# Start-up path of the metaformer kernel reworked: split zeroing semaphores, separate bias loads, pad rows issued from the scalar engine, and an earlier slot for the convolved channels in the fill

A Trainium2 kernel in raw Bass, reviewed for correctness before it was run.

## The reference

~~~python
import numpy as np
import jax
import jax.numpy as jnp
def _softmax(x, axis=-1):
    return jax.nn.softmax(x, axis=axis)
def _gelu(x):
    return jax.nn.gelu(x, approximate=True)
def _silu(x):
    return jax.nn.silu(x)
def _sigmoid(x):
    return jax.nn.sigmoid(x)
def _layernorm(x, axis=-1, eps=1e-05):
    m = jnp.mean(x, axis=axis, keepdims=True)
    v = jnp.var(x, axis=axis, keepdims=True)
    return (x - m) / jnp.sqrt(v + eps)
def _scatter_add(tgt, idx, src, axis=0):
    return tgt.at[idx].add(src)
def _segment_sum(src, seg, n):
    return jax.ops.segment_sum(src, seg, n)
kernel_name = 'mk_metaformer_d1_conv_nchw96_r2_35d614'
def setup_inputs(seed: int=0):
    np.random.seed(seed)
    _w = jnp.asarray
    def _rec_inputs():
        import jax
        import jax.numpy as jnp
        _gk = jax.random.key(seed)
        x = -0.0002221 + 1 * jax.random.normal(jax.random.fold_in(_gk, 1), (4, 48, 128, 128), jnp.float32)
        return x
    x = _rec_inputs()
    def _L0_conv_setup():
        import jax, jax.numpy as jnp
        import numpy as np
        DN = ('NCHW', 'OIHW', 'NCHW')
        def _conv(x, w, padding):
            return jax.lax.conv_general_dilated(x, w, (1, 1), padding, dimension_numbers=DN)
        key = jax.random.key(seed)
        k0, k1, k2, k3, k4 = jax.random.split(key, 5)
        B, C, H, W = (4, 48, 128, 128)
        hidden = int(C * 2.66)
        dc = C // 4
        x = jax.random.normal(k0, (B, C, H, W), jnp.float32)
        w_pc = jax.random.normal(k1, (dc, dc, 3, 3), jnp.float32) * 0.05
        w_in = jax.random.normal(k2, (2 * hidden, C, 1, 1), jnp.float32) * 0.05
        fft_w = jnp.ones((2 * hidden, 1, 1, 8, 5), jnp.float32) + 0.05 * jax.random.normal(k3, (2 * hidden, 1, 1, 8, 5), jnp.float32)
        w_out = jax.random.normal(k4, (C, hidden, 1, 1), jnp.float32) * 0.05
        return {'x': x, 'w_pc': w_pc, 'w_in': w_in, 'fft_w': fft_w, 'w_out': w_out}
    _L0_conv_all = _L0_conv_setup()
    _L0_conv_in = {k: v for k, v in _L0_conv_all.items() if k in ('w_pc', 'w_in', 'fft_w', 'w_out')}
    del _L0_conv_all
    def _L0_ffn_setup():
        import jax, jax.numpy as jnp
        import numpy as np
        def _float_quantize(x, exp_bits, man_bits):
            bias = 2 ** (exp_bits - 1) - 1
            _, e = jnp.frexp(x)
            e = e - 1
            e = jnp.maximum(e, 1 - bias)
            scale = jnp.exp2((e - man_bits).astype(x.dtype))
            q = jnp.round(x / scale) * scale
            max_val = jnp.asarray((2.0 - 2.0 ** (-man_bits)) * 2.0 ** bias, x.dtype)
            q = jnp.where(jnp.abs(q) > max_val, jnp.sign(q) * jnp.inf, q)
            return jnp.where(x == 0, jnp.zeros_like(x), q)
        EXP_MUL, MAN_MUL = (5, 2)
        EXP_ACC, MAN_ACC = (5, 10)
        q_mul = lambda x: _float_quantize(x, EXP_MUL, MAN_MUL)
        q_acc = lambda x: _float_quantize(x, EXP_ACC, MAN_ACC)
        def _qlinear(x, W, b):
            y = q_acc(jnp.einsum('bsk,nk->bsn', q_mul(x), q_mul(W)))
            return q_acc(y + q_mul(b))
        key = jax.random.key(seed)
        ks = jax.random.split(key, 5)
        n_embd, hidden = (48, 4 * 48)
        B, S = (16, 2048)
        s_in = 1.0 / np.sqrt(n_embd)
        s_h = 1.0 / np.sqrt(hidden)
        return {'x': jax.random.normal(ks[0], (B, S, n_embd), jnp.float32), 'W1': jax.random.normal(ks[1], (hidden, n_embd), jnp.float32) * s_in, 'b1': jax.random.normal(ks[2], (hidden,), jnp.float32) * s_in, 'W2': jax.random.normal(ks[3], (n_embd, hidden), jnp.float32) * s_h, 'b2': jax.random.normal(ks[4], (n_embd,), jnp.float32) * s_h}
    _L0_ffn_all = _L0_ffn_setup()
    _L0_ffn_in = {k: v for k, v in _L0_ffn_all.items() if k in ('W1', 'b1', 'W2', 'b2')}
    del _L0_ffn_all
    return {'x': x, 'L0_conv_w_pc': _L0_conv_in['w_pc'], 'L0_conv_w_in': _L0_conv_in['w_in'], 'L0_conv_fft_w': _L0_conv_in['fft_w'], 'L0_conv_w_out': _L0_conv_in['w_out'], 'L0_ffn_W1': _L0_ffn_in['W1'], 'L0_ffn_b1': _L0_ffn_in['b1'], 'L0_ffn_W2': _L0_ffn_in['W2'], 'L0_ffn_b2': _L0_ffn_in['b2']}
def reference(x, L0_conv_w_pc, L0_conv_w_in, L0_conv_fft_w, L0_conv_w_out, L0_ffn_W1, L0_ffn_b1, L0_ffn_W2, L0_ffn_b2):
    import jax
    import jax.numpy as jnp
    def _L0_conv_ref(x, w_pc, w_in, fft_w, w_out):
        import jax, jax.numpy as jnp
        import numpy as np
        DN = ('NCHW', 'OIHW', 'NCHW')
        def _conv(x, w, padding):
            return jax.lax.conv_general_dilated(x, w, (1, 1), padding, dimension_numbers=DN)
        P = 8
        dc = w_pc.shape[0]
        x1 = _conv(x[:, :dc], w_pc, 'SAME')
        x = jnp.concatenate([x1, x[:, dc:]], axis=1)
        x = _conv(x, w_in, 'VALID')
        B, C, H, W = x.shape
        xp = x.reshape(B, C, H // P, P, W // P, P).transpose(0, 1, 2, 4, 3, 5)
        xf = jnp.fft.rfft2(xp) * fft_w
        xp = jnp.fft.irfft2(xf, s=(P, P))
        x = xp.transpose(0, 1, 2, 4, 3, 5).reshape(B, C, H, W)
        a, b = jnp.split(x, 2, axis=1)
        x = jax.nn.gelu(a, approximate=False) * b
        return _conv(x, w_out, 'VALID')
    def _L0_ffn_ref(x, W1, b1, W2, b2):
        import jax, jax.numpy as jnp
        import numpy as np
        def _float_quantize(x, exp_bits, man_bits):
            bias = 2 ** (exp_bits - 1) - 1
            _, e = jnp.frexp(x)
            e = e - 1
            e = jnp.maximum(e, 1 - bias)
            scale = jnp.exp2((e - man_bits).astype(x.dtype))
            q = jnp.round(x / scale) * scale
            max_val = jnp.asarray((2.0 - 2.0 ** (-man_bits)) * 2.0 ** bias, x.dtype)
            q = jnp.where(jnp.abs(q) > max_val, jnp.sign(q) * jnp.inf, q)
            return jnp.where(x == 0, jnp.zeros_like(x), q)
        EXP_MUL, MAN_MUL = (5, 2)
        EXP_ACC, MAN_ACC = (5, 10)
        q_mul = lambda x: _float_quantize(x, EXP_MUL, MAN_MUL)
        q_acc = lambda x: _float_quantize(x, EXP_ACC, MAN_ACC)
        def _qlinear(x, W, b):
            y = q_acc(jnp.einsum('bsk,nk->bsn', q_mul(x), q_mul(W)))
            return q_acc(y + q_mul(b))
        h = jax.nn.relu(_qlinear(x, W1, b1))
        y = _qlinear(h, W2, b2)
        return y
    def _gn(v, G=32, eps=1e-05):
        B_, C_, H_, W_ = v.shape
        g = v.reshape(B_, G, C_ // G, H_, W_)
        m = jnp.mean(g, axis=(2, 3, 4), keepdims=True)
        s = jnp.var(g, axis=(2, 3, 4), keepdims=True)
        return ((g - m) / jnp.sqrt(s + eps)).reshape(v.shape)
    def _ln_c(v, eps=1e-06):
        m = jnp.mean(v, axis=1, keepdims=True)
        s = jnp.var(v, axis=1, keepdims=True)
        return (v - m) / jnp.sqrt(s + eps)
    def _ln_t(v, eps=1e-05):
        m = jnp.mean(v, axis=-1, keepdims=True)
        s = jnp.var(v, axis=-1, keepdims=True)
        return (v - m) / jnp.sqrt(s + eps)
    def _to_tokens(v):
        B_, C_, H_, W_ = v.shape
        return v.reshape(B_, C_, H_ * W_).transpose(0, 2, 1)
    def _from_tokens(t, like):
        B_, C_, H_, W_ = like.shape
        return t.transpose(0, 2, 1).reshape(B_, C_, H_, W_)
    x = x + _L0_conv_ref(_ln_c(x), L0_conv_w_pc, L0_conv_w_in, L0_conv_fft_w, L0_conv_w_out)
    t = _to_tokens(x)
    t = t + _L0_ffn_ref(_ln_t(t), L0_ffn_W1, L0_ffn_b1, L0_ffn_W2, L0_ffn_b2)
    x = _from_tokens(t, x)
    return x
_drawn_inputs = setup_inputs
def setup_inputs(seed=0):
    import zlib
    import numpy as np
    out = dict(_drawn_inputs(seed))
    spreads = {}
    factors = {'L0_conv_fft_w': 3.627}
    for name, (base, spread) in spreads.items():
        noise = np.random.default_rng([zlib.crc32(name.encode()), seed]).standard_normal(out[name].shape)
        drawn = base * np.exp(spread * noise) if base else spread * noise
        out[name] = jnp.asarray(drawn.astype(out[name].dtype))
    for name, factor in factors.items():
        out[name] = (out[name] * factor).astype(out[name].dtype)
    return out
~~~

## The kernel before

This version passed the check below.

Parts that the change does not touch are left out, as marked.

~~~python
from contextlib import ExitStack
import numpy as np
import concourse.bass as bass
from concourse import mybir
F32 = mybir.dt.float32
F16 = mybir.dt.float16
F8 = mybir.dt.float8e5
ALU = mybir.AluOpType
ACT = mybir.ActivationFunctionType
AX_X = mybir.AxisListType.X
BATCH, CH, H, W = 4, 48, 128, 128
CC = CH // 4
HID2 = 2 * int(CH * 2.66)
HID = HID2 // 2
FF = 4 * CH
PATCH = 8
NF = PATCH * PATCH
PX = 128
TW = 2 * PATCH
PAIRS = W // TW
BAND = PATCH * W
SPI = H // (2 * PATCH)
STEPS = BATCH * SPI
HALF = 64
SPAN = HALF + CH
PW = W + 2
PR = H + 2
PLANE = BATCH * PR * PW
SROW = 2 * PATCH
CG = SROW // 2
SCALE = 1024.0
FSCALE = 0.125
REST = CH - CC
KC = CH + CC
KSPAN = HALF + KC
KP = 2 * 3 * CC
# ... lines 37 to 64 left out
def metaformer_kernel(nc, x, w_pc, w_in, fft_w, w_out, w1, b1, w2, b2, fwd_d, inv_d, sel_d, eye_d, out):
    with ExitStack() as ctx:
        def sb(name, shape, dt=F32):
            return ctx.enter_context(nc.sbuf_tensor(name, shape, dt))
        def sem(name):
            return ctx.enter_context(nc.semaphore(name))
# ... lines 71 to 77 left out
        raw_w1 = sb("raw_w1", [96, 2, CH])
        raw_w2 = sb("raw_w2", [CH, FF])
        raw_pc = sb("raw_pc", [KP, 3, CC])
        raw_b = sb("raw_b", [128, 3])
        b8 = sb("b8", [128, 3], F8)
        bq = sb("bq", [128, 3])
        win32 = sb("win32", [KC, HID2])
        win = sb("win", [128, 2, HID2], F16)
        wt32 = sb("wt32", [40, HID2])
        freq_w = sb("freq_w", [2 * NF, 2, HID2])
        wout = sb("wout", [HID, HALF])
        pc32 = sb("pc32", [KP, 3, CC])
        wpc = sb("wpc", [KP, 3, 32], F16)
        l1 = sb("l1", [128, 3, 128], F8)
        l2 = sb("l2", [128, 3, 128], F8)
        neg_half = sb("neg_half", [128, 2 * PAIRS])
        zero_row = sb("zero_row", [96, PW], F16)
        xin = sb("xin", [128, 2, BAND])
        xord = sb("xord", [128, BAND])
        xres = sb("xres", [128, 2, BAND])
        xpix = sb("xpix", [128, PAIRS, 128])
        xcen = sb("xcen", [128, 2, 2 * PAIRS, REST])
# ... lines 100 to 102 left out
        rm_t = sb("rm_t", [32, 128])
        zpix = sb("zpix", [128, 2, PAIRS, 128])
        cx = sb("cx", [CC * CG, 2 * W])
        crm = sb("crm", [CC * CG, 2, 2 * W])
        cz = sb("cz", [CC * CG, 2 * W])
        cz16 = sb("cz16", [CC * CG, 2, 2, PW], F16)
        taps = sb("taps", [KP, SROW * PW], F16)
        convs = sb("convs", [128, 4, PX])
        zh = sb("zh", [128, PAIRS, 128], F16)
# ... lines 112 to 119 left out
        st2 = sb("st2", [128, 8, 2 * PAIRS])
        qpix = sb("qpix", [128, PAIRS, 128])
        q8 = sb("q8", [SPAN, PAIRS, PX], F8)
        hid16 = sb("hid16", [128, 6, 512], F16)
        hid8 = sb("hid8", [128, 6, 512], F8)
        y16 = sb("y16", [SPAN, PAIRS, PX], F16)
        ob = sb("ob", [SPAN, BAND])
        bank = [ctx.enter_context(nc.psum_tensor(f"misc{i}", [128, 512], F32)) for i in range(4)]
        mixp = [ctx.enter_context(nc.psum_tensor(f"mixp{i}", [128, 512], F32)) for i in range(2)]
        inva = ctx.enter_context(nc.psum_tensor("inva", [128, 512], F32))
        invb = ctx.enter_context(nc.psum_tensor("invb", [128, 512], F32))
        rm_d = nc.dram_tensor("rm_scratch", [2, 2, SROW, W], F32).ap()
        cz_d = nc.dram_tensor("cz_scratch", [2, CC, BATCH * PR, PW], F16).ap()
        eye_in = sem("eye_in")
        const_in = sem("const_in")
        x_in = [sem(f"x_in{p}") for p in range(2)]
        xres_in = [sem(f"xres_in{p}") for p in range(2)]
        cx_in = sem("cx_in")
        rm_out = sem("rm_out")
        rm_in = sem("rm_in")
        pads_out = sem("pads_out")
        cz_out = sem("cz_out")
        col_in = sem("col_in")
        out_stored = sem("out_stored")
        wT = sem("wT")
        xT_done = sem("xT_done")
        stream_done = sem("stream_done")
        conv_done = sem("conv_done")
# ... lines 148 to 156 left out
        xord_ready = sem("xord_ready")
        xpix_ready = sem("xpix_ready")
        convs_ready = sem("convs_ready")
        conv_read = sem("conv_read")
        hi_ready = sem("hi_ready")
        gelu_ready = sem("gelu_ready")
        rmT_ready = sem("rmT_ready")
        tpix_ready = sem("tpix_ready")
        q8_ready = sem("q8_ready")
        hid16_ready = sem("hid16_ready")
        hid8_ready = sem("hid8_ready")
        y16_ready = sem("y16_ready")
        x_zeroed = sem("x_zeroed")
        zeroed = sem("zeroed")
        set_dve = sem("set_dve")
        wT_out = sem("wT_out")
        set_done = sem("set_done")
        sum1 = sem("sum1")
        mean1 = sem("mean1")
        stat1 = sem("stat1")
        mr_ready = sem("mr_ready")
        lo_ready = sem("lo_ready")
        gmix_ready = sem("gmix_ready")
        h_ready = sem("h_ready")
        tch_ready = sem("tch_ready")
        sum2 = sem("sum2")
# ... lines 183 to 194 left out
        chi = sem("chi")
        cz_ready = sem("cz_ready")
        tsq_ready = sem("tsq_ready")
        pow2 = sem("pow2")
# ... lines 199 to 202 left out
        def upto(count, most=None):
            if not isinstance(count, int):
                return count
            return max(count if most is None else min(count, most), 0)
        FIRST, LAST = 8, STEPS - 4
        TOTAL = STEPS + 6
        UNROLL = 4
        def live(t, behind):
            u, c = t
            return (not isinstance(u, int)) or 0 <= c - behind < STEPS
        def at(t, behind):
            u, c = t
            return c - behind if isinstance(u, int) else UNROLL * u + (c - behind)
        def nth(t, behind):
            u, c = t
            return (c - behind) // 2 if isinstance(u, int) else UNROLL // 2 * u + (c - behind) // 2
        def ring(t, behind, size=2):
            return (t[1] - behind) % size
        def run(eng, step, setup=None, first=None):
            for t in range(FIRST):
                if t == first:
                    setup()
                step((0, t))
            with eng.Fori(0, (LAST - FIRST) // UNROLL) as u:
                for c in range(UNROLL):
                    step((u, FIRST + c))
# ... lines 229 to 240 left out
        def _(sp):
            def load_x(t, behind):
                n = at(t, behind)
                for j in range(2):
                    sp.dma_start(xin[HALF * j:HALF * j + CH, ring(t, behind), :],
                                 xv[image(n), n % SPI, j]).then_inc(x_in[ring(t, behind)], 16)
            def load_cx(t, behind):
                n = at(t, behind)
                sp.dma_start(cx[:], x_rows[image(n), n % SPI, 0:CC]).then_inc(cx_in, 16)
            def load_res(t, behind):
                n = at(t, behind)
                for j in range(2):
                    sp.dma_start(xres[HALF * j:HALF * j + CH, ring(t, behind), :],
                                 xv[image(n), n % SPI, j]).then_inc(xres_in[ring(t, behind)], 16)
            sp.dma_start(eye[:], eye_d).then_inc(eye_in, 16)
            sp.wait_ge(x_zeroed, 1)
            load_x((0, 0), 0)
            load_cx((0, 0), 0)
            load_x((0, 0), -1)
            sp.dma_start(raw_fft[:], fft_w.rearrange("(g p) a b u v -> p g (a b u v)", g=2)).then_inc(const_in, 16)
            w_in_rows = w_in.rearrange("(g p) c a b -> p g (c a b)", g=2)
            sp.dma_start(raw_in[:, :, 0:CC], w_in_rows[:, :, 0:CC]).then_inc(const_in, 16)
            sp.dma_start(raw_in[:, :, CC:KC], w_in_rows).then_inc(const_in, 16)
            sp.dma_start(raw_out[:], w_out.rearrange("o c a b -> o (c a b)")).then_inc(const_in, 16)
            sp.dma_start(raw_w1[:], w1.rearrange("(g p) c -> p g c", g=2)).then_inc(const_in, 16)
            sp.dma_start(raw_w2[:], w2).then_inc(const_in, 16)
            for dst, src in ((sel, sel_d), (fwd, fwd_d), (inv, inv_d)):
                sp.dma_start(dst[:], src).then_inc(const_in, 16)
            def setup():
                sp.wait_ge(zeroed, 1)
                with nc.allow_non_contiguous_dma(reason="small weights, once"):
                    for part in range(2):
                        for dx in range(3):
                            sp.dma_start(raw_pc[part * 3 * CC:(part + 1) * 3 * CC, dx, :],
                                         w_pc[:, :, :, dx].rearrange("o i dy -> (i dy) o")).then_inc(const_in, 16)
                    sp.dma_start(raw_b[:, 0:1], b1[0:128].rearrange("(p o) -> p o", o=1)).then_inc(const_in, 16)
                    for j in range(2):
                        sp.dma_start(raw_b[HALF * j:HALF * j + HALF, 1:2],
                                     b1[128:FF].rearrange("(p o) -> p o", o=1)).then_inc(const_in, 16)
                        sp.dma_start(raw_b[HALF * j:HALF * j + CH, 2:3],
                                     b2.rearrange("(p o) -> p o", o=1)).then_inc(const_in, 16)
            def pads():
                for part in range(2):
                    for r in (0, PR - 1):
                        images = cz_d[part].rearrange("c (b r) w -> c b r w", b=BATCH)
                        sp.dma_start(images[:, :, r, :], zero_row[0:CC, :].unsqueeze(1).to_broadcast([CC, BATCH, PW]))\
                          .then_inc(pads_out, 16)
            def rows_out(t):
                a = at(t, 0)
                sp.wait_ge(rmT_ready, upto(a + 1))
                for kind in range(2):
                    for j in range(2):
                        q = (kind * 2 + j) * PAIRS
                        dst = rm_d[ring(t, 0), kind, j * PATCH:(j + 1) * PATCH]
                        sp.dma_start(dst.rearrange("r (i w) -> i r w", w=TW),
                                     rm_t[q:q + PAIRS, :].rearrange("i (r w) -> i r w", w=TW))\
                          .then_inc(rm_out, 16)
            def rows_in(t):
                a = at(t, 0)
                sp.wait_ge(rm_out, upto(64 * (a + 1)))
                sp.wait_ge(csub, upto(a))
                sp.sem_inc(sp_held, 1)
                for kind in range(2):
                    src = rm_d[ring(t, 0), kind].rearrange("(g q) w -> g (q w)", g=CG)
                    sp.dma_start(crm[:, kind, :], src.unsqueeze(0).to_broadcast([CC, CG, 2 * W]))\
                      .then_inc(rm_in, 16)
            def step(t):
                a, n, m, k, l = (at(t, d) for d in (0, 3, 4, 5, 6))
                early = isinstance(t[0], int) and t[1] < 2
                if live(t, -1) and not (isinstance(t[0], int) and t[1] == 0):
                    sp.wait_ge(xord_ready, upto(a))
                    sp.sem_inc(sp_held, 1)
                    load_x(t, -1)
                if live(t, 3):
                    sp.wait_ge(tch_ready, upto(2 * (n - 1)))
                    sp.sem_inc(sp_held, 1)
                    load_res(t, 3)
                if early:
                    if a == 0:
                        setup()
                    rows_out(t)
                if live(t, 0) and not (isinstance(a, int) and a == 0):
                    sp.wait_ge(cmul, upto(a))
                    sp.sem_inc(sp_held, 1)
                    load_cx(t, 0)
                if early:
                    rows_in(t)
                    if a == 0:
                        pads()
                if live(t, 1):
                    sp.wait_ge(cz_ready, upto(a))
                    sp.sem_inc(sp_held, 1)
                    for part in range(2):
                        dst = cz_d[part, :, bass.ds(rows16(at(t, 1)) + 1, SROW), :]
                        sp.dma_start(dst.rearrange("c (g q) w -> c g (q w)", g=CG),
                                     cz16[:, part].rearrange("p q w -> p (q w)")).then_inc(cz_out, 16)
                if live(t, 2):
                    c = at(t, 2)
                    if isinstance(c, int) and c == 0:
                        sp.wait_ge(pads_out, 16 * 4)
                    sp.wait_ge(cz_out, upto(32 * (c + 2), 32 * STEPS))
                    sp.sem_inc(sp_held, 1)
                    sp.wait_ge(stream_done, upto(c))
                    sp.sem_inc(sp_held, 1)
                    src = bass.AP(cz_d.tensor, rows16(c) * PW, [[PLANE, 2 * CC], [PW, 3], [1, SROW * PW]])
                    sp.dma_start(taps[:], src).then_inc(col_in, 16)
                if live(t, 6):
                    sp.wait_ge(out_ready, upto(l + 1))
                    sp.sem_inc(sp_held, 1)
                    for j in range(2):
                        sp.dma_start(ov[image(l), l % SPI, j], ob[HALF * j:HALF * j + CH, :])\
                          .then_inc(out_stored, 16)
                if live(t, 0) and not early:
                    rows_out(t)
                    rows_in(t)
            run(sp, step)
            sp.wait_ge(out_stored, 32 * STEPS)
            sp.wait_ge(cz_out, 32 * STEPS)
            sp.wait_ge(rm_out, 64 * STEPS)
        @block.tensor
        def _(pe):
            def setup():
                pe.wait_ge(const_in, 16 * (9 + 6 + 5))
                for g in range(2):
                    pe.transpose(inva[0:KC, g * HID:(g + 1) * HID], raw_in[:, g, :], eye[0:HID, 0:HID])
                    pe.transpose(inva[0:40, HID2 + g * HID:HID2 + (g + 1) * HID], raw_fft[:, g, :], eye[0:HID, 0:HID])
                pe.transpose(invb[0:HID, 0:CH], raw_out[:], eye[0:CH, 0:CH])
                for g in range(2):
                    pe.transpose(invb[0:CH, 64 + g * 96:64 + (g + 1) * 96], raw_w1[:, g, :], eye[0:96, 0:96])
                pe.transpose(mixp[0][0:128, 0:CH], raw_w2[:, 0:128], eye[0:CH, 0:CH])
                pe.transpose(mixp[0][0:64, 64:64 + CH], raw_w2[:, 128:FF], eye[0:CH, 0:CH]).then_inc(wT, 1)
                pe.wait_ge(wT_out, 1)
                pe.matmul(mixp[1][:, 0:HID2], sel[:], wt32[:], start=True, stop=True).then_inc(wT, 1)
            def mix(t, s):
                n = at(t, 3)
# ... lines 376 to 378 left out
                for e in range(2):
                    for zpart, wpart in ((zh, 0), (zl, 0), (zh, 1), (zl, 1)):
                        for q in range(2):
                            r0 = HALF * q
                            mm = pe.matmul(mixp[q][:, e * HID2:(e + 1) * HID2],
                                           zpart[r0:r0 + KC, 2 * s + e, :], win[r0:r0 + KC, wpart, :],
                                           start=(e == 0 and zpart is zh and wpart == 0),
                                           stop=(zpart is zl and wpart == 1), skip_group_check=True)
                            if e == 1 and zpart is zl and wpart == 1:
                                mm.then_inc(mix_done, 1)
            def inverse(t, behind, s):
# ... lines 390 to 400 left out
                mm.then_inc(inv_done, 1)
            def project(t, half, dst):
                m = at(t, 4)
                pe.wait_ge(h_ready, upto(4 * m + 2 * half + 2))
                for j in range(2):
                    mm = pe.matmul(dst[HALF * j:HALF * j + HALF, :], wout[:], hbuf[:, half, j, :, :],
                                   start=True, stop=True, skip_group_check=True)
                mm.then_inc(proj_done, 1)
            def stream(t):
                c, k, m = (at(t, d) for d in (2, 5, 4))
                if isinstance(t[0], int) and c == 0:
                    pe.wait_ge(set_done, 1)
                if live(t, 5):
# ... lines 414 to 416 left out
                pe.wait_ge(col_in, upto(16 * (c + 1)))
                rows = taps[:].rearrange("p (r w) -> p r w", w=PW)
                for dx in range(3):
                    for g in range(4):
                        w0 = 2 * TW * g + dx
                        src = rows[:, :, w0:w0 + 2 * TW].rearrange("p r (i w) -> p i r w", w=TW)
                        mm = pe.matmul(bank[2][32 * g:32 * g + 32, :], wpc[:, dx, :], src,
                                       start=(dx == 0), stop=(dx == 2), skip_group_check=True)
                mm.then_inc(stream_done, 1)
# ... lines 426 to 431 left out
            def rows(t, behind):
                a, n, m = (at(t, d) for d in (behind, 3, 4))
                pe.wait_ge(mr_ready, upto(a + 1))
                pe.wait_ge(mr_half, upto(a + 1))
                if isinstance(t[0], int):
                    pe.wait_ge(lo_ready, upto(2 * n + 2))
                pe.wait_ge(rmT_ready, upto(a))
# ... lines 439 to 441 left out
            def hidden(t, c, g, dst):
                pe.sem_inc(pe_held, 1)
                pe.matmul(dst[:], l1[0:SPAN, g, :], q8[:, 4 * c:4 * c + 4, :], start=True, stop=True,
                          skip_group_check=True).then_inc(hid_done, 1)
            def step(t):
                a, n, m, k, l = (at(t, d) for d in (0, 3, 4, 5, 6))
                peeled = isinstance(t[0], int)
                if peeled:
                    before = lambda behind: min(t[1] - behind, STEPS)
# ... lines 451 to 505 left out
                if live(t, 5):
# ... lines 507 to 511 left out
                    for i in range(PAIRS):
                        mm = pe.transpose(bank[i // 4][0:SPAN, (i % 4) * PX:(i % 4 + 1) * PX],
                                          qpix[:, i, 0:SPAN], eye[:])
                        if i % 4 == 3:
                            mm.then_inc(qT_done, 1)
# ... lines 517 to 548 left out
                if live(t, 3):
                    inverse(t, 3, 1)
                if live(t, 0) and not (peeled and a == 0):
                    rows(t, 0)
                if live(t, 2):
# ... lines 554 to 562 left out
        def _(act):
# ... lines 564 to 574 left out
            def activations(k, c, groups):
                for g in groups:
                    act.wait_ge(relu_ready, upto(6 * k + 3 * c + g + 1))
                    if c == 0 and g == 0:
                        act.wait_ge(y_done, upto(2 * k))
                    act.sem_inc(act_held, 1)
                    act.activation(hid8[:, 3 * c + g, :], hid16[:, 3 * c + g, :], ACT.Copy, saturate=False)\
                       .then_inc(hid8_ready, 1)
            def rows(t, behind):
                a = at(t, behind)
                act.wait_ge(rmT_done, upto(a + 1))
                act.wait_ge(rm_out, upto(64 * a))
                act.activation(rm_t[:], bank[3][0:32, 0:128], ACT.Copy).then_inc(rmT_ready, 1)
            def order_x(t, behind):
                a = at(t, behind)
                act.wait_ge(x_in[ring(t, behind)], upto(32 * (nth(t, behind) + 1)))
                act.wait_ge(xT_done, upto(2 * a))
                act.activation(xord[:].rearrange("p (i r w) -> p i r w", r=PATCH, w=TW),
                                tiles(xin[:, ring(t, behind), :]), ACT.Copy).then_inc(xord_ready, 1)
            order_x((0, 0), 0)
            def step(t):
                a, n, m, k, l = (at(t, d) for d in (0, 3, 4, 5, 6))
                filling = isinstance(t[0], int) and t[1] < 3
                if live(t, 0):
                    for q in range(2):
                        act.wait_ge(xT_done, upto(2 * a + q + 1))
                        if q == 0:
                            act.wait_ge(xcen_ready, upto(a))
                            act.wait_ge(sum1, upto(a))
                            act.wait_ge(xsq_ready, upto(a))
                        src = bank[q][:].rearrange("p (i c) -> p i c", c=128)[:, :, 0:SPAN]
                        act.activation(xpix[:, 4 * q:4 * q + 4, 0:SPAN], src, ACT.Copy).then_inc(xpix_ready, 1)
# ... lines 607 to 616 left out
                if live(t, 6):
                    act.wait_ge(out_ready, upto(l))
                    for q in range(2):
                        act.wait_ge(y_done, upto(2 * l + q + 1))
                        act.activation(y16[:, 4 * q:4 * q + 4, :].rearrange("p i c -> p (i c)"),
                                       bank[1 + q][0:SPAN, :], ACT.Copy).then_inc(y16_ready, 1)
                if filling and t[1] == 1:
                    rows(t, 1)
                if filling and t[1] > 0:
                    rows(t, 0)
                if live(t, -1):
                    order_x(t, -1)
                if live(t, 5):
                    for q in range(2):
                        act.wait_ge(qT_done, upto(2 * k + q + 1))
                        act.wait_ge(hid_done, upto(6 * k))
                        act.sem_inc(act_held, 1)
                        act.activation(q8[:, 4 * q:4 * q + 4, :].rearrange("p i c -> p (i c)"),
                                       bank[q][0:SPAN, :], ACT.Copy, saturate=False)\
                           .then_inc(q8_ready, 1)
                if live(t, 5):
# ... lines 638 to 651 left out
                if live(t, 3):
                    gelu(t, 3, 1)
                if live(t, 0) and not filling:
                    rows(t, 0)
                if live(t, 2):
# ... lines 657 to 662 left out
                if live(t, 2):
                    act.wait_ge(conv_done, upto(c + 1))
                    dst = halves(zpix[:, ring(t, 2)])[:, :, 0:2 * CC].rearrange("p (g u) c -> p g u c", u=4)
                    src = bank[2][:].rearrange("p (u g c) -> p g u c", u=4, g=4)[:, :, :, 0:2 * CC]
                    act.activation(dst, src, ACT.Copy, scale=1.0 / SCALE).then_inc(conv_read, 1)
                if live(t, 3):
                    gelu(t, 3, 2)
            def setup():
                act.wait_ge(zeroed, 1)
            run(act, step, setup, 1)
        @block.vector
        def _(dve):
            dve.memset(neg_half[:], -0.5).then_inc(set_dve, 1)
            dve.memset(rm[:], 0.0).then_inc(set_dve, 1)
            dve.memset(xin[:, 0, :], 0.0).then_inc(set_dve, 1)
            dve.memset(xin[:, 1, :], 0.0).then_inc(set_dve, 1)
            dve.wait_ge(set_dve, 4)
            dve.sem_inc(x_zeroed, 1)
            for tile in (raw_b, zero_row, cz16):
                dve.memset(tile[:], 0.0).then_inc(set_dve, 1)
            dve.wait_ge(set_dve, 7)
            for tile in (xres, zpix, qpix, win, wout, l1, l2, wpc):
                dve.memset(tile[:], 0.0).then_inc(set_dve, 1)
            dve.wait_ge(set_dve, 15)
            dve.sem_inc(zeroed, 1)
            def setup():
                dve.wait_ge(wT, 1)
                dve.tensor_copy(wt32[:], inva[0:40, HID2:2 * HID2]).then_inc(wT_out, 1)
                dve.tensor_copy(b8[:], raw_b[:], saturate=False).then_inc(set_dve, 1)
                dve.tensor_scalar(win32[:], inva[0:KC, 0:HID2], SCALE, None, ALU.mult).then_inc(set_dve, 1)
                dve.tensor_scalar(pc32[:], raw_pc[:], SCALE, None, ALU.mult).then_inc(set_dve, 1)
                dve.tensor_copy(wout[:, 0:CH], invb[0:HID, 0:CH]).then_inc(set_dve, 1)
                for j in range(2):
                    p0 = HALF * j
                    dve.tensor_copy(l1[p0:p0 + CH, j, :], invb[0:CH, 64:64 + 128], saturate=False).then_inc(set_dve, 1)
                    dve.tensor_copy(l1[p0:p0 + CH, 2, p0:p0 + HALF], invb[0:CH, 64 + 128:64 + FF], saturate=False)\
                       .then_inc(set_dve, 1)
                    dve.tensor_copy(l2[:, j, p0:p0 + CH], mixp[0][:, 0:CH], saturate=False).then_inc(set_dve, 1)
                    dve.tensor_copy(l2[p0:p0 + HALF, 2, p0:p0 + CH], mixp[0][0:HALF, 64:64 + CH], saturate=False)\
                       .then_inc(set_dve, 1)
                dve.wait_ge(wT, 2)
                for e in range(2):
                    dve.tensor_copy(freq_w[:, e, :], mixp[1][:, 0:HID2]).then_inc(set_dve, 1)
                dve.wait_ge(set_dve, 15 + 14)
                dve.tensor_copy(bq[:], b8[:]).then_inc(set_dve, 1)
                for base in (0, HALF):
                    dve.tensor_copy(win[base:base + KC, 0, :], win32[:]).then_inc(set_dve, 1)
                dve.tensor_copy(wpc[:, :, 0:CC], pc32[:]).then_inc(set_dve, 1)
                dve.wait_ge(set_dve, 15 + 18)
                dve.tensor_tensor(win[0:KC, 1, :], win32[:], win[0:KC, 0, :], ALU.subtract).then_inc(set_dve, 1)
                dve.tensor_tensor(wpc[:, :, CC:2 * CC], pc32[:], wpc[:, :, 0:CC], ALU.subtract).then_inc(set_dve, 1)
                dve.wait_ge(set_dve, 15 + 20)
                dve.tensor_copy(win[HALF:HALF + KC, 1, :], win[0:KC, 1, :]).then_inc(set_done, 1)
                dve.wait_ge(set_done, 1)
            def low_parts(t, q):
                n = at(t, 3)
                dve.wait_ge(hi_ready, upto(2 * n + q + 1))
                dve.tensor_tensor(zl[0:KSPAN, 4 * q:4 * q + 4, :].rearrange("p i c -> p (i c)"),
                                  bank[(3, 0)[q]][0:KSPAN, :],
                                  zh[0:KSPAN, 4 * q:4 * q + 4, :].rearrange("p i c -> p (i c)"),
                                  ALU.subtract).then_inc(lo_ready, 1)
            def weigh(t, s):
                n = at(t, 3)
                dve.wait_ge(inv_done, upto(8 * n + 2 * s - 2))
# ... lines 727 to 731 left out
            def gate(t, behind, s):
# ... lines 733 to 737 left out
                dve.tensor_tensor(hbuf[:, s // 2, :, 2 * e:2 * e + 2, :],
                                  gact[:, s % 2].rearrange("p (j i c) -> p j i c", j=2, i=2),
                                  invb[0:HID, :].rearrange("p (j i c) -> p j i c", j=2, i=2),
                                  ALU.mult).then_inc(h_ready, 1)
            def residual(t, half):
                m = at(t, 4)
                dve.wait_ge(proj_done, upto(2 * m + half + 1))
                dve.wait_ge(xres_in[ring(t, 4)], upto(32 * (nth(t, 4) + 1)))
                dve.wait_ge(out_ready, upto(m - 3))
                split = lambda b: b.rearrange("p (i r w) -> p i r w", i=4, w=TW)
                dst = tch[:, ring(t, 4, 4), 4 * half:4 * half + 4, :].rearrange("p i x -> p (i x)")
                dve.tensor_tensor(split(dst), split(bank[(3, 2)[half]][:]),
                                  tiles(xres[:, ring(t, 4), :])[:, 4 * half:4 * half + 4],
                                  ALU.add).then_inc(tch_ready, 1)
            def rows(t, behind):
# ... lines 753 to 764 left out
            def step(t):
# ... lines 766 to 773 left out
                if live(t, 5):
                    dve.wait_ge(tcen_ready, upto(k + 1))
                    dve.wait_ge(pow2, upto(k + 1))
                    dve.wait_ge(qT_done, upto(2 * k))
                    rstd = st2[:, 6, :].unsqueeze(2).to_broadcast([128, 2 * PAIRS, CH])
                    dve.tensor_tensor(halves(qpix)[:, :, 0:CH], tcen[:], rstd, ALU.mult)\
                       .then_inc(qpix_ready, 1)
                if live(t, 3):
                    low_parts(t, 0)
                if live(t, 0):
                    dve.wait_ge(sum1, upto(a + 1))
                    dve.tensor_scalar(st1[:, 2, :], st1[:, 0, :], 1.0 / CH, None, ALU.mult).then_inc(mean1, 1)
                if isinstance(a, int) and a == 1:
                    rows(t, 1)
                if live(t, 3):
# ... lines 789 to 818 left out
                if live(t, 3):
                    weigh(t, 2)
                if live(t, 0) and not (isinstance(a, int) and a == 0):
                    rows(t, 0)
                if live(t, 4):
# ... lines 824 to 845 left out
                if live(t, 3):
                    weigh(t, 3)
                if live(t, 3):
                    gate(t, 3, 2)
            run(dve, step, setup, 2)
        @block.gpsimd
        def _(pool):
            def convolved_channels(t):
                z = at(t, 1)
                czr = cz[:].rearrange("p (q w) -> p q w", w=W)
                pool.wait_ge(cx_in, upto(16 * (z + 1)))
                pool.wait_ge(rm_in, upto(32 * (z + 1)))
                pool.tensor_tensor(cz[:], cx[:], crm[:, 0], ALU.mult).then_inc(cmul, 1)
                pool.wait_ge(cmul, upto(z + 1))
                pool.tensor_tensor(cz[:], cz[:], crm[:, 1], ALU.subtract).then_inc(csub, 1)
                pool.wait_ge(csub, upto(z + 1))
                pool.wait_ge(cz_out, upto(32 * z))
                pool.sem_inc(pool_held, 1)
                pool.tensor_copy(cz16[:, 0, :, 1:1 + W], czr).then_inc(chi, 1)
                pool.wait_ge(chi, upto(z + 1))
                pool.tensor_tensor(cz16[:, 1, :, 1:1 + W], czr, cz16[:, 0, :, 1:1 + W], ALU.subtract)\
                    .then_inc(cz_ready, 1)
            def step(t):
                a, n, m, k, l = (at(t, d) for d in (0, 3, 4, 5, 6))
                filling = isinstance(t[0], int) and t[1] < 3
                if live(t, 0):
                    pool.wait_ge(xpix_ready, upto(2 * a + 2))
                    pool.wait_ge(stat1, upto(4 * a))
                    xs = halves(xpix)[:, :, 0:CH]
                    pool.tensor_tensor(xsq[:], xs, xs, ALU.mult).then_inc(xsq_ready, 1)
                if not filling and live(t, 1):
                    convolved_channels(t)
                if live(t, 0):
                    st1 = st1s[:, ring(t, 0)]
                    pool.wait_ge(mean1, upto(a + 1))
                    pool.wait_ge(zpix_ready, upto(a - 1))
                    mean = st1[:, 2, :].unsqueeze(2).to_broadcast([128, 2 * PAIRS, REST])
                    pool.tensor_tensor(xcen[:, ring(t, 0)], halves(xpix)[:, :, CC:CH], mean, ALU.subtract)\
                        .then_inc(xcen_ready, 1)
                if live(t, 6):
# ... lines 886 to 891 left out
                if live(t, 0):
# ... lines 893 to 896 left out
                    pool.wait_ge(rmT_done, upto(a))
                    pool.sem_inc(pool_held, 1)
                    pool.tensor_copy(rm[:, 0], st1[:, 6, :].rearrange("p (i j) -> p j i", j=2))\
                        .then_inc(mr_half, 1)
                if filling and live(t, 1):
                    convolved_channels(t)
                if live(t, 4):
# ... lines 904 to 908 left out
                    pool.wait_ge(qpix_ready, upto(m))
                    mean = st2[:, 2, :].unsqueeze(2).to_broadcast([128, 2 * PAIRS, CH])
                    pool.tensor_tensor(tcen[:], halves(tpix)[:, :, 0:CH], mean, ALU.subtract)\
                        .then_inc(tcen_ready, 1)
                if live(t, 1):
                    z = at(t, 1)
                    pool.wait_ge(xcen_ready, upto(z + 1))
                    pool.wait_ge(pow1, upto(z + 1))
                    pool.wait_ge(coef_done, upto(2 * (z - 2) + 2))
                    rstd = st1s[:, ring(t, 1), 6, :].unsqueeze(2).to_broadcast([128, 2 * PAIRS, REST])
                    pool.tensor_tensor(halves(zpix[:, ring(t, 1)])[:, :, 2 * CC:KC], xcen[:, ring(t, 1)], rstd, ALU.mult)\
                       .then_inc(zpix_ready, 1)
                if live(t, 4):
                    pool.wait_ge(stat2, upto(4 * m + 4))
                    pool.tensor_tensor(st2[:, 6, :], st2[:, 5, :], neg_half[:], ALU.pow).then_inc(pow2, 1)
            pool.wait_ge(x_zeroed, 1)
            def setup():
                pool.wait_ge(zeroed, 1)
            run(pool, step, setup, 1)
_INS = ['x', 'L0_conv_w_pc', 'L0_conv_w_in', 'L0_conv_fft_w', 'L0_conv_w_out',
        'L0_ffn_W1', 'L0_ffn_b1', 'L0_ffn_W2', 'L0_ffn_b2']
def kernel(**inputs):
    import numpy as _np
    import concourse.bacc as _bacc
    from concourse import mybir as _mybir
    from concourse.bass_utils import run_bass_kernel_spmd as _run
    nc = _bacc.Bacc("TRN2", target_bir_lowering=False, num_devices=1)
    arrays, args = {}, []
    named = [(n, _np.ascontiguousarray(inputs[n])) for n in _INS]
    named += list(zip(("forward_basis", "inverse_basis", "weight_spread", "identity"), transform_constants()))
    for name, a in named:
        arrays[f"in_{name}_dram"] = a
        args.append(nc.dram_tensor(f"in_{name}_dram", a.shape, _mybir.dt.from_np(a.dtype), kind="ExternalInput").ap())
    args.append(nc.dram_tensor("out_0_dram", (BATCH, CH, H, W), F32, kind="ExternalOutput").ap())
# ... lines 943 to 946 left out
~~~

## The change

The change shortens the pipeline fill. The first input band can load as soon as its own half of `xin` is zeroed. The zero pad rows go out on the scalar engine's queue, and the bias loads leave the path that gates the weight transposes. The pool engine takes up its steady-state order one step earlier, with an added wait that protects `cz`.

~~~diff
--- before.py
+++ after.py
@@ -131,8 +131,9 @@
         rm_d = nc.dram_tensor("rm_scratch", [2, 2, SROW, W], F32).ap()
         cz_d = nc.dram_tensor("cz_scratch", [2, CC, BATCH * PR, PW], F16).ap()
         eye_in = sem("eye_in")
         const_in = sem("const_in")
+        bias_in = sem("bias_in")
         x_in = [sem(f"x_in{p}") for p in range(2)]
         xres_in = [sem(f"xres_in{p}") for p in range(2)]
         cx_in = sem("cx_in")
         rm_out = sem("rm_out")
@@ -165,9 +166,11 @@
         q8_ready = sem("q8_ready")
         hid16_ready = sem("hid16_ready")
         hid8_ready = sem("hid8_ready")
         y16_ready = sem("y16_ready")
+        row_zeroed = sem("row_zeroed")
         x_zeroed = sem("x_zeroed")
+        small_set = sem("small_set")
         zeroed = sem("zeroed")
         set_dve = sem("set_dve")
         wT_out = sem("wT_out")
         set_done = sem("set_done")
@@ -255,8 +258,9 @@
             sp.dma_start(eye[:], eye_d).then_inc(eye_in, 16)
             sp.wait_ge(x_zeroed, 1)
             load_x((0, 0), 0)
             load_cx((0, 0), 0)
+            sp.wait_ge(x_zeroed, 2)
             load_x((0, 0), -1)
             sp.dma_start(raw_fft[:], fft_w.rearrange("(g p) a b u v -> p g (a b u v)", g=2)).then_inc(const_in, 16)
             w_in_rows = w_in.rearrange("(g p) c a b -> p g (c a b)", g=2)
             sp.dma_start(raw_in[:, :, 0:CC], w_in_rows[:, :, 0:CC]).then_inc(const_in, 16)
@@ -272,20 +276,16 @@
                     for part in range(2):
                         for dx in range(3):
                             sp.dma_start(raw_pc[part * 3 * CC:(part + 1) * 3 * CC, dx, :],
                                          w_pc[:, :, :, dx].rearrange("o i dy -> (i dy) o")).then_inc(const_in, 16)
-                    sp.dma_start(raw_b[:, 0:1], b1[0:128].rearrange("(p o) -> p o", o=1)).then_inc(const_in, 16)
+            def biases():
+                with nc.allow_non_contiguous_dma(reason="small weights, once"):
+                    sp.dma_start(raw_b[:, 0:1], b1[0:128].rearrange("(p o) -> p o", o=1)).then_inc(bias_in, 16)
                     for j in range(2):
                         sp.dma_start(raw_b[HALF * j:HALF * j + HALF, 1:2],
-                                     b1[128:FF].rearrange("(p o) -> p o", o=1)).then_inc(const_in, 16)
+                                     b1[128:FF].rearrange("(p o) -> p o", o=1)).then_inc(bias_in, 16)
                         sp.dma_start(raw_b[HALF * j:HALF * j + CH, 2:3],
-                                     b2.rearrange("(p o) -> p o", o=1)).then_inc(const_in, 16)
-            def pads():
-                for part in range(2):
-                    for r in (0, PR - 1):
-                        images = cz_d[part].rearrange("c (b r) w -> c b r w", b=BATCH)
-                        sp.dma_start(images[:, :, r, :], zero_row[0:CC, :].unsqueeze(1).to_broadcast([CC, BATCH, PW]))\
-                          .then_inc(pads_out, 16)
+                                     b2.rearrange("(p o) -> p o", o=1)).then_inc(bias_in, 16)
             def rows_out(t):
                 a = at(t, 0)
                 sp.wait_ge(rmT_ready, upto(a + 1))
                 for kind in range(2):
@@ -318,16 +318,16 @@
                 if early:
                     if a == 0:
                         setup()
                     rows_out(t)
+                    if a == 0:
+                        biases()
                 if live(t, 0) and not (isinstance(a, int) and a == 0):
                     sp.wait_ge(cmul, upto(a))
                     sp.sem_inc(sp_held, 1)
                     load_cx(t, 0)
                 if early:
                     rows_in(t)
-                    if a == 0:
-                        pads()
                 if live(t, 1):
                     sp.wait_ge(cz_ready, upto(a))
                     sp.sem_inc(sp_held, 1)
                     for part in range(2):
@@ -359,9 +359,9 @@
             sp.wait_ge(rm_out, 64 * STEPS)
         @block.tensor
         def _(pe):
             def setup():
-                pe.wait_ge(const_in, 16 * (9 + 6 + 5))
+                pe.wait_ge(const_in, 16 * (9 + 6))
                 for g in range(2):
                     pe.transpose(inva[0:KC, g * HID:(g + 1) * HID], raw_in[:, g, :], eye[0:HID, 0:HID])
                     pe.transpose(inva[0:40, HID2 + g * HID:HID2 + (g + 1) * HID], raw_fft[:, g, :], eye[0:HID, 0:HID])
                 pe.transpose(invb[0:HID, 0:CH], raw_out[:], eye[0:CH, 0:CH])
@@ -590,8 +590,14 @@
                 act.wait_ge(x_in[ring(t, behind)], upto(32 * (nth(t, behind) + 1)))
                 act.wait_ge(xT_done, upto(2 * a))
                 act.activation(xord[:].rearrange("p (i r w) -> p i r w", r=PATCH, w=TW),
                                 tiles(xin[:, ring(t, behind), :]), ACT.Copy).then_inc(xord_ready, 1)
+            act.wait_ge(row_zeroed, 1)
+            for part in range(2):
+                for r in (0, PR - 1):
+                    images = cz_d[part].rearrange("c (b r) w -> c b r w", b=BATCH)
+                    act.dma_start(images[:, :, r, :], zero_row[0:CC, :].unsqueeze(1).to_broadcast([CC, BATCH, PW]))\
+                      .then_inc(pads_out, 16)
             order_x((0, 0), 0)
             def step(t):
                 a, n, m, k, l = (at(t, d) for d in (0, 3, 4, 5, 6))
                 filling = isinstance(t[0], int) and t[1] < 3
@@ -671,25 +677,22 @@
                 act.wait_ge(zeroed, 1)
             run(act, step, setup, 1)
         @block.vector
         def _(dve):
+            dve.memset(zero_row[:], 0.0).then_inc(row_zeroed, 1)
+            for half in range(2):
+                dve.memset(xin[:, half, :], 0.0).then_inc(x_zeroed, 1)
             dve.memset(neg_half[:], -0.5).then_inc(set_dve, 1)
             dve.memset(rm[:], 0.0).then_inc(set_dve, 1)
-            dve.memset(xin[:, 0, :], 0.0).then_inc(set_dve, 1)
-            dve.memset(xin[:, 1, :], 0.0).then_inc(set_dve, 1)
-            dve.wait_ge(set_dve, 4)
-            dve.sem_inc(x_zeroed, 1)
-            for tile in (raw_b, zero_row, cz16):
+            dve.wait_ge(set_dve, 2)
+            dve.sem_inc(small_set, 1)
+            for tile in (raw_b, cz16, xres, zpix, qpix, win, wout, l1, l2, wpc):
                 dve.memset(tile[:], 0.0).then_inc(set_dve, 1)
-            dve.wait_ge(set_dve, 7)
-            for tile in (xres, zpix, qpix, win, wout, l1, l2, wpc):
-                dve.memset(tile[:], 0.0).then_inc(set_dve, 1)
-            dve.wait_ge(set_dve, 15)
+            dve.wait_ge(set_dve, 12)
             dve.sem_inc(zeroed, 1)
             def setup():
                 dve.wait_ge(wT, 1)
                 dve.tensor_copy(wt32[:], inva[0:40, HID2:2 * HID2]).then_inc(wT_out, 1)
-                dve.tensor_copy(b8[:], raw_b[:], saturate=False).then_inc(set_dve, 1)
                 dve.tensor_scalar(win32[:], inva[0:KC, 0:HID2], SCALE, None, ALU.mult).then_inc(set_dve, 1)
                 dve.tensor_scalar(pc32[:], raw_pc[:], SCALE, None, ALU.mult).then_inc(set_dve, 1)
                 dve.tensor_copy(wout[:, 0:CH], invb[0:HID, 0:CH]).then_inc(set_dve, 1)
                 for j in range(2):
@@ -702,17 +705,19 @@
                        .then_inc(set_dve, 1)
                 dve.wait_ge(wT, 2)
                 for e in range(2):
                     dve.tensor_copy(freq_w[:, e, :], mixp[1][:, 0:HID2]).then_inc(set_dve, 1)
-                dve.wait_ge(set_dve, 15 + 14)
+                dve.wait_ge(bias_in, 16 * 5)
+                dve.tensor_copy(b8[:], raw_b[:], saturate=False).then_inc(set_dve, 1)
+                dve.wait_ge(set_dve, 12 + 14)
                 dve.tensor_copy(bq[:], b8[:]).then_inc(set_dve, 1)
                 for base in (0, HALF):
                     dve.tensor_copy(win[base:base + KC, 0, :], win32[:]).then_inc(set_dve, 1)
                 dve.tensor_copy(wpc[:, :, 0:CC], pc32[:]).then_inc(set_dve, 1)
-                dve.wait_ge(set_dve, 15 + 18)
+                dve.wait_ge(set_dve, 12 + 18)
                 dve.tensor_tensor(win[0:KC, 1, :], win32[:], win[0:KC, 0, :], ALU.subtract).then_inc(set_dve, 1)
                 dve.tensor_tensor(wpc[:, :, CC:2 * CC], pc32[:], wpc[:, :, 0:CC], ALU.subtract).then_inc(set_dve, 1)
-                dve.wait_ge(set_dve, 15 + 20)
+                dve.wait_ge(set_dve, 12 + 20)
                 dve.tensor_copy(win[HALF:HALF + KC, 1, :], win[0:KC, 1, :]).then_inc(set_done, 1)
                 dve.wait_ge(set_done, 1)
             def low_parts(t, q):
                 n = at(t, 3)
@@ -854,8 +859,9 @@
                 z = at(t, 1)
                 czr = cz[:].rearrange("p (q w) -> p q w", w=W)
                 pool.wait_ge(cx_in, upto(16 * (z + 1)))
                 pool.wait_ge(rm_in, upto(32 * (z + 1)))
+                pool.wait_ge(cz_ready, upto(z))
                 pool.tensor_tensor(cz[:], cx[:], crm[:, 0], ALU.mult).then_inc(cmul, 1)
                 pool.wait_ge(cmul, upto(z + 1))
                 pool.tensor_tensor(cz[:], cz[:], crm[:, 1], ALU.subtract).then_inc(csub, 1)
                 pool.wait_ge(csub, upto(z + 1))
@@ -866,9 +872,9 @@
                 pool.tensor_tensor(cz16[:, 1, :, 1:1 + W], czr, cz16[:, 0, :, 1:1 + W], ALU.subtract)\
                     .then_inc(cz_ready, 1)
             def step(t):
                 a, n, m, k, l = (at(t, d) for d in (0, 3, 4, 5, 6))
-                filling = isinstance(t[0], int) and t[1] < 3
+                filling = isinstance(t[0], int) and t[1] < 2
                 if live(t, 0):
                     pool.wait_ge(xpix_ready, upto(2 * a + 2))
                     pool.wait_ge(stat1, upto(4 * a))
                     xs = halves(xpix)[:, :, 0:CH]
@@ -920,9 +926,9 @@
                        .then_inc(zpix_ready, 1)
                 if live(t, 4):
                     pool.wait_ge(stat2, upto(4 * m + 4))
                     pool.tensor_tensor(st2[:, 6, :], st2[:, 5, :], neg_half[:], ALU.pow).then_inc(pow2, 1)
-            pool.wait_ge(x_zeroed, 1)
+            pool.wait_ge(small_set, 1)
             def setup():
                 pool.wait_ge(zeroed, 1)
             run(pool, step, setup, 1)
 _INS = ['x', 'L0_conv_w_pc', 'L0_conv_w_in', 'L0_conv_fft_w', 'L0_conv_w_out',
~~~

## The check

The check is the build for the chip, then a run in the instruction-level simulator with its race detector on. The run must end, and the outputs must be finite and agree with the reference within bounds. The ways it can end:

A. it passes
B. a data race: two accesses to the same memory (SBUF, PSUM or DRAM) that nothing orders, a PSUM bank conflict among them
C. a semaphore race: a wait that different increments can meet, or an increment or clear that is not ordered with a wait and can change what the wait sees
D. deadlock or hang: instructions wait on each other for ever, whether the build finds the cycle, the simulator stops, or the run times out
E. NaN or inf turns up in an output or on the way
F. wrong values: finite, but they differ from the reference by more than the check allows
G. a read of memory that was never written or still holds another tile's data, or an access out of bounds
H. the build refuses the kernel: no space, an operand or instruction that the hardware rules do not allow, or a check of the builder such as low-precision accumulation
I. the chip stops the program with an error

## The review, before the run

**Deadlock through `bias_in` (examined first).** DVE setup, run before step 2, now holds at `dve.wait_ge(bias_in, 16 * 5)`. SP issues those loads only after `rows_out` of step 0, which waits for `rmT_ready` 1.
- That needs ACT `rows(t, 1)` in step 1, DVE `rows(t, 1)` at `a == 1`, and Pool's first `mr_half` in step 0. All of these precede DVE setup.
- PE first waits for `set_done` at `c == 0`, which is step 2.
- No cycle appears. The exact place of PE's first `rows` call is in omitted lines. DVE and ACT both place theirs in step 1, and PE must match for the earlier version to have run.

**Pool order at t = 2.** `filling` becomes `t[1] < 2`, so the convolution for z = 1 runs before `xcen` and `mr_half` of step 2.
- It waits for `cx_in` 32, `rm_in` 64, `cz_ready` 1 and `cz_out` 32. SP produces the DMA counts in its step 1.
- SP step 1 needs `rmT_ready` 2, `cmul` 1, `csub` 1 and `cz_ready` 1. All come from step 1 of the other engines and none from Pool step 2, so this is not circular.

**`cz` reuse.** In steady state, SP waits for `cz_ready` before `rows_in`, so `rm_in` orders the previous read of `cz` before the next multiply. In step 1 `rows_in` comes before that wait, so the chain is missing for z = 1. The new `pool.wait_ge(cz_ready, upto(z))` supplies it: exactly z increments exist at that point, on peeled and looped trips alike. This matters because, per the Trainium skill's GPSIMD page, program order alone does not order the Q7 cores. `cx`, `crm` and `cz16` remain guarded by `cmul`, `csub` and `cz_out`.

**Counts.**
- `set_dve`: 2 small memsets plus 10 tiles make 12. Setup adds 3 + 8 + 2 + 1 (`b8`) = 14, then 4, then 2. These match the waits 12 + 14, 12 + 18 and 12 + 20.
- `const_in`: 9 early loads and 6 `raw_pc` loads match `16 * (9 + 6)`.
- `bias_in`: 1 + 2·2 = 5 loads.
- `pads_out`: 4 DMAs, matching `16 * 4`.
- Each DMA total is waited for in full, so no partial completion can satisfy it.

**`xin` and `x_zeroed`.** DVE increments once per half, in order. SP waits for 1 before ring 0 and for 2 before ring 1. The loads and the other half's memset touch disjoint columns. ACT reads the zero partitions behind `x_in`, which inherits that order.

**`neg_half` and `rm`.** `small_set` follows `wait_ge(set_dve, 2)`, and Pool waits for it before any step. PE sees `rm` only through `mr_ready` and `mr_half`.

**`raw_b`.** SP's setup waits for `zeroed`, which covers its memset, before `biases()`. DVE reads it after all five loads. `bq` reads `b8` after count 26.

**Pad rows.** ACT waits for `row_zeroed` before reading `zero_row`, which is never rewritten. The destinations are rows 0 and `PR - 1` of each image, while `cz_out` writes the rows between, so the two queues write different bytes. SP still waits for `pads_out` before the first `taps` read. The Trainium skill's DMA page allows plain copies from the ACT queue, and the access pattern is unchanged.

**PE knowledge after the smaller wait.** The `raw_pc` loads are still issued after `zeroed`, so `const_in` 240 still implies the memsets. The PSUM accesses in setup keep their order; only `b8` moves, and it touches SBUF alone.

**Numerics and build.** Arithmetic, shapes and dtypes are unchanged. Three more semaphores are modest against the 256 on the core, of which some are reserved.

**Least trusted place.** The moved convolution at t = 2 deserves the least trust. An ordering that passed through Pool's later signals could have been relied on in omitted code. The visible consumers of `cmul`, `csub` and `cz_ready` are SP and Pool, and each has its direct wait.

Chances: A 86%, B 5%, C 2%, D 4%, E 0.5%, F 1%, G 0.5%, H 0.5%, I 0.5%.

Forecast: A.

## The result

The version passed the check. It also gave the right result on a Trainium2 chip.

## An earlier try

An earlier version of this change failed with a data race:

~~~text
RaceCondition: Single-core race (core 0)
WRITE(cz) without proper synchronization with prior op READ(cz) which is Pool instruction #17, but this WRITE is only synchronized with Pool instructions through #16.
Prior Instruction I-8405 :  PL TensorTensor wait:S[chi]>=1 out=[dt.float16@cz16_set+261:[[520, 96], [130, 2], [1, 128]]] in=[dt.float32@cz_set:[[256, 96], [1, 256]], dt.float16@cz16_set+1:[[520, 96], [130, 2], [1, 128]]] op=AluOpType.subtract  update:S[cz_ready]++1
Current Instruction I-8415 :  PL TensorTensor wait:S[rm_in]>=64 out=[dt.float32@cz_set:[[256, 96], [1, 256]]] in=[dt.float32@cx_set:[[256, 96], [1, 256]], dt.float32@crm_set:[[512, 96], [1, 256]]] op=AluOpType.mult  update:S[cmul]++1
~~~

From that version to this one:

~~~diff
--- before.py
+++ after.py
@@ -854,18 +854,19 @@
                     gate(t, 3, 2)
             run(dve, step, setup, 2)
         @block.gpsimd
         def _(pool):
             def convolved_channels(t):
                 z = at(t, 1)
                 czr = cz[:].rearrange("p (q w) -> p q w", w=W)
                 pool.wait_ge(cx_in, upto(16 * (z + 1)))
                 pool.wait_ge(rm_in, upto(32 * (z + 1)))
+                pool.wait_ge(cz_ready, upto(z))
                 pool.tensor_tensor(cz[:], cx[:], crm[:, 0], ALU.mult).then_inc(cmul, 1)
                 pool.wait_ge(cmul, upto(z + 1))
                 pool.tensor_tensor(cz[:], cz[:], crm[:, 1], ALU.subtract).then_inc(csub, 1)
                 pool.wait_ge(csub, upto(z + 1))
                 pool.wait_ge(cz_out, upto(32 * z))
                 pool.sem_inc(pool_held, 1)
                 pool.tensor_copy(cz16[:, 0, :, 1:1 + W], czr).then_inc(chi, 1)
                 pool.wait_ge(chi, upto(z + 1))
                 pool.tensor_tensor(cz16[:, 1, :, 1:1 + W], czr, cz16[:, 0, :, 1:1 + W], ALU.subtract)\
~~~

## Which parts matter

Each of these was run through the same check:

- the change without its part at lines 259 to 322 (from `load_x((0, 0), -1)`) of the kernel before: failed with a data race ("RaceCondition: Single-core race (core 0) / WRITE(xin) without proper synchronization with prior op WRITE(xin) which is DVE instruction #3, but this WRITE is only synchronized with DVE instructions through #2. The current op is SDMA packets on HWDGE queue of SP (qSPDynamicHW) engines 0,1,2,3,4,5,6,7,8,9,10,11,12,13,14,15 (#4 on engine 0). / Prior Instruction I-6541 : DVE Memset out=[dt.float32@xin_set+1024:[[2048, 128], [1, 1024]]] mode=Const constant=0  update:S[x_zeroed]++1")
- the change without its part at lines 594 to 691 (from `order_x((0, 0), 0)`) of the kernel before: deadlocked ("DeadlockException: Deadlock detected! / simulate(): machine quiescent with 25 timeline(s) still parked — deadlock: /   core 0 I-4826: parked on SemWait { wait: SyncWait { sync_type: semaphore, id: 104, ant_name: Some("x_in1"), wait_mode: sem_ge_imm, wait_value: Some(32), wait_reg: None }, receive_overhead_ns: 4 }")
- the change without its part at lines 706 to 714 (from `dve.wait_ge(set_dve, 15 + 14)`) of the kernel before: deadlocked ("DeadlockException: Deadlock detected! / simulate(): machine quiescent with 12 timeline(s) still parked — deadlock: /   core 0 I-1019: parked on SemWait { wait: SyncWait { sync_type: semaphore, id: 149, ant_name: Some("mr_ready"), wait_mode: sem_ge_imm, wait_value: Some(3), wait_reg: None }, receive_overhead_ns: 12 }")

## Why

The version holds because, as far as the printed code shows, each ordering it removed has a replacement, and every changed threshold matches the increments it is meant to wait for.

**`cz` reuse.** `filling` became `t[1] < 2`, so trip t = 2 runs the z = 1 convolution ahead of `xcen`.
- From z = 2 on, SP passes `sp.wait_ge(cz_ready, upto(a))` before `rows_in`, so `rm_in` carries the order.
- At SP trip 1, `early` puts `rows_in` before that wait. Of the z = 0 convolution it has waited for nothing later than `csub`, which precedes the last read of `cz`.
- The earlier try failed there. Its write waits `S[rm_in]>=64`, so z = 1. The racing read waits `S[chi]>=1` and raises `cz_ready`, so z = 0.
- `pool.wait_ge(cz_ready, upto(z))` is the whole difference between that try and this version.
- In the kernel before, the t = 2 convolution came after `pool.wait_ge(zpix_ready, upto(a - 1))`. At a = 2 that waits for 1, raised by a Pool instruction later than the read. This probably supplied the order; no run isolates it.

**The two halves of `xin`.** DVE now raises `x_zeroed` once per half. SP waits for 1 before ring 0 and for 2 before ring 1. Without the SP part, `load_x((0, 0), -1)` raced with DVE instruction #3. In code order #1 is `zero_row`, #2 is `xin` half 0 and #3 is half 1.

**Producer and threshold together.** With the ACT and DVE part left out, the old DVE raises `x_zeroed` once. SP's `sp.wait_ge(x_zeroed, 2)` stands before `load_x((0, 0), -1)`, so SP stops there and that load is never issued. The parked wait on `x_in1` for 32 is the first ring-1 band, as in ACT's `order_x(t, -1)` at trip 0. That variant also never raises `small_set`, on which Pool waits before its first trip.

**`set_dve`.** Start-up gives 2 + 10 = 12. Setup gives 3 + 8 + 2 plus the moved `b8`, 14 in all.
- Without the part at 706 to 714, `b8` is gone, so the total is 12 + 13 = 25 against a wait for 29.
- DVE runs setup before its step 2, so it never reaches that step's `rows`.
- The parked `mr_ready` for 3 fits PE's `pe.wait_ge(mr_ready, upto(a + 1))` at a = 2. Other waiters may stand in lines left out.

**`bias_in`.** In SP's trip 0, `biases()` stands after `rows_out`, which waits for `rmT_ready` 1. In DVE, `rows(t, 1)` runs in trip 1, and the setup holding `dve.wait_ge(bias_in, 16 * 5)` runs before trip 2. DVE has therefore done its share of the first row transposes before it waits. Moving that setup to trip 1 would probably close a cycle (not run).

**`const_in`.** The five bias loads left this semaphore, so 9 + 6 loads remain, matching `16 * (9 + 6)`. Keeping the old 320 would stop PE for ever (not run).

**Pads.** ACT waits for `row_zeroed` before reading `zero_row`, and SP still waits for `pads_out` 64 before the first `taps` read. Dropping either wait was not run.

No run tests the new `cz_ready` wait beyond z = 1, where the code already has the chain through `rm_in`. PE's first `rows` call is in lines left out; that it is placed well follows only from the pass.

## On a chip

The version also gave the right result on a Trainium2 chip, but one right run does not test every timing. The Trainium skill's GPSIMD reference warns about reading partitions that a different core wrote, whereas both sides of the `cz` conflict cover the same 96 partitions. Whether the earlier try would give wrong data on silicon is therefore not shown.

## The review in hindsight

The review was right, and the deciding step was the paragraph on `cz` reuse. It found that SP waits for `cz_ready` before `rows_in` in steady state but after it in trip 1, "so the chain is missing for z = 1". The earlier try failed at exactly that z, and the place the review trusted least was the same one. Its remark on waiting for 2 before ring 1 is borne out by the run without the SP part. Its count of 12 + 14 agrees with the pass and with the deadlock of the run that kept the wait for 29.

One reason it gave is too broad. It wrote that the wait "matters because, per the Trainium skill's GPSIMD page, program order alone does not order the Q7 cores". That page's hazard is a read of partitions written by another core. Here the multiply and the subtract both address `cz` on the same 96 partitions, so each core meets its own rows. The detector's demand for a completion wait is what the run shows; a hazard on silicon is not.

The review also did not ask what had ordered the z = 1 multiply before the move. Naming the `zpix_ready` wait that used to come first would probably have explained why the new wait was needed only now.

## What to carry to other kernels

When work moves earlier in a pipeline's fill, list the waits it used to follow: one that looks unrelated may have been ordering a buffer's reuse. Check the peeled trips apart from the steady state, since a chain through another engine can be absent in a single early trip. When a semaphore is split or a producer moves, recount every threshold: one increment too few can hang the kernel, and a threshold met too early can leave a race.
